# A change to a kernel

A Trainium2 kernel in Tile for eight cores. Each change is traced through the code before it is run; then its result is given, and at the end why.

## The inputs

From the reference program:

~~~python
kernel_name = 'mk_adj_preln_d4_adj_r2_d3ea9e'
~~~

The reference program's inputs, by name, type and shape, before any split over the cores:

~~~text
x: bfloat16 [8, 1024, 256]
adj: bfloat16 [8, 1024, 1024]
L0_gnn_Wq_w: bfloat16 [256, 256]
L0_gnn_Wq_b: bfloat16 [256]
L0_gnn_Wk_w: bfloat16 [256, 256]
L0_gnn_Wk_b: bfloat16 [256]
L0_gnn_Wv_w: bfloat16 [256, 256]
L0_gnn_Wv_b: bfloat16 [256]
L1_gnn_w: bfloat16 [256, 256]
L2_gnn_W: bfloat16 [256, 512]
L3_gnn_Wv: bfloat16 [256, 256]
L3_gnn_bv: bfloat16 [256]
L3_gnn_aw: bfloat16 [512, 1]
L3_gnn_ab: bfloat16 [1]
L3_gnn_Wk: bfloat16 [3, 256, 256]
L3_gnn_bk: bfloat16 [3, 256]
~~~

## The kernel

This version passes the check below.

~~~python
from concourse import mybir
from concourse.masks import make_identity
from concourse.libnrt import (
    PhysicalAddress,
    get_dma_mask_from_physical,
    logical_to_physical_core_id,
)
BF = mybir.dt.bfloat16
F32 = mybir.dt.float32
ALU = mybir.AluOpType
ACT = mybir.ActivationFunctionType
P = 128
NC = 8
D = 256
LN_EPS = 1e-5
SHARD = ("core_a", "core_b", "hbm")
def input_shard_spec():
    return {"x": (SHARD, None, None), "adj": (SHARD, None, None)}
def kernel(tc, ins, outs):
    nc = tc.nc
    out = outs[0]
    x, adj = ins["x"], ins["adj"]
    with (
        tc.sbuf_pool(name="sb", bufs=1) as sb,
        tc.sbuf_pool(name="wk", bufs=3) as wk,
        tc.psum_pool(name="ps", bufs=1) as ps,
        nc.allow_low_precision("bf16 matmul operands"),
        nc.allow_non_contiguous_dma("bias columns"),
    ):
        def mmtile(name):
            return ps.tile([P, 512], F32, name=name, tag="mm", bufs=4)
        def mmtile_bf(name):
            return ps.tile([P, 1024], BF, name=name, tag="mm", bufs=4)
        def acctile(name, w=512):
            return ps.tile([P, w], F32, name=name, tag="acc", bufs=4)
        V, S, G, T, SY = nc.vector, nc.scalar, nc.gpsimd, nc.tensor, nc.sync
        S.preload_act_table_set("natural_log_exp_and_others")
        order = tc.manual_schedule()
        order.__enter__()
        xin = [sb.tile([P, 2, D], BF, name=f"xin{g}") for g in range(4)]
        xr = x[0].rearrange("(c p) d -> p c d", p=P)
        wq = sb.tile([P, 2, D], BF, name="wq")
        wkk = sb.tile([P, 2, D], BF, name="wkk")
        bkc = sb.tile([P, 2], BF, name="bkc")
        bqc = sb.tile([P, 2], BF, name="bqc")
        adjn = [sb.tile([P, 1024], BF, name=f"adjn{c}") for c in range(NC)]
        wv = sb.tile([P, 2, D], BF, name="wv")
        bvb = sb.tile([P, D], BF, name="bvb")
        for g in range(2):
            SY.dma_start(out=xin[g][:], in_=xr[:, 2 * g:2 * g + 2, :])
        S.dma_start(out=wq[:], in_=ins["L0_gnn_Wq_w"][:].rearrange("(o p) d -> p o d", p=P))
        S.dma_start(out=wkk[:], in_=ins["L0_gnn_Wk_w"][:].rearrange("(o p) d -> p o d", p=P))
        for g in range(2, 4):
            SY.dma_start(out=xin[g][:], in_=xr[:, 2 * g:2 * g + 2, :])
        SY.dma_start(out=bqc[:], in_=ins["L0_gnn_Wq_b"][:].rearrange("(o p) -> p o", p=P))
        SY.dma_start(out=bkc[:], in_=ins["L0_gnn_Wk_b"][:].rearrange("(o p) -> p o", p=P))
        for c in range(4):
            SY.dma_start(out=adjn[c][:], in_=adj[0, c * P:(c + 1) * P, :])
        SY.dma_start(out=wv[:], in_=ins["L0_gnn_Wv_w"][:].rearrange("(o p) d -> p o d", p=P))
        SY.dma_start(out=bvb[:], in_=ins["L0_gnn_Wv_b"][:].unsqueeze(0).to_broadcast([P, D]))
        for c in range(4, NC):
            SY.dma_start(out=adjn[c][:], in_=adj[0, c * P:(c + 1) * P, :])
        ident = sb.tile([P, P], BF, name="ident")
        make_identity(nc, ident[:])
        w1 = sb.tile([P, 2, D], BF, name="w1")
        SY.dma_start(out=w1[:], in_=ins["L1_gnn_w"][:].rearrange("(f p) o -> p f o", p=P))
        w2 = sb.tile([P, 2, 512], BF, name="w2")
        SY.dma_start(out=w2[:], in_=ins["L2_gnn_W"][:].rearrange("(o p) f -> p o f", p=P))
        wk3 = sb.tile([P, 3, 2, D], BF, name="wk3")
        SY.dma_start(out=wk3[:].rearrange("p k f o -> p (k f) o"), in_=ins["L3_gnn_Wk"][:].rearrange("k (f p) o -> p (k f) o", p=P))
        u = sb.tile([P, 2, 2], F32, name="u")
        ub = sb.tile([P, 2], F32, name="ub")
        ubs = sb.tile([P, 4], F32, name="ubs")
        usf = sb.tile([P, 2, 3], F32, name="usf")
        ush = sb.tile([P, 2, 3], BF, name="ush")
        usl = sb.tile([P, 2, 3], BF, name="usl")
        ubh = sb.tile([P, 3], BF, name="ubh")
        ubl = sb.tile([P, 3], BF, name="ubl")
        u2b = sb.tile([P, 2, P], BF, name="u2b")
        bks = sb.tile([P, D], F32, name="bks")
        wv3 = sb.tile([P, 2, D], BF, name="wv3")
        awb = sb.tile([P, 512], BF, name="awb")
        bv3b = sb.tile([P, D], BF, name="bv3b")
        abb = sb.tile([P, 1], BF, name="abb")
        bk3 = sb.tile([P, 3, D], BF, name="bk3")
        G.dma_start(out=wv3[:], in_=ins["L3_gnn_Wv"][:].rearrange("(f p) o -> p f o", p=P))
        G.dma_start(out=awb[:], in_=ins["L3_gnn_aw"][:, :].rearrange("a b -> b a").to_broadcast([P, 512]))
        G.dma_start(out=bv3b[:], in_=ins["L3_gnn_bv"][:].unsqueeze(0).to_broadcast([P, D]))
        G.dma_start(out=abb[:], in_=ins["L3_gnn_ab"][:].unsqueeze(0).to_broadcast([P, 1]))
        for k in range(3):
            G.dma_start(out=bk3[:, k], in_=ins["L3_gnn_bk"][k:k + 1].to_broadcast([P, D]))
        epsc = sb.tile([P, 1], F32, name="epsc")
        V.memset(epsc[:], LN_EPS)
        ones = sb.tile([P, P], BF, name="ones")
        V.memset(ones[:], 1.0)
        vaug = sb.tile([P, NC, 257], BF, name="vaug")
        V.memset(vaug[:, :, 256:257], 1.0)
        g2 = sb.tile([P, NC, 257], BF, name="g2")
        V.memset(g2[:, :, 256:257], 1.0)
        wtile = sb.tile([P, 512], BF, name="wtile")
        V.memset(wtile[:], 1.0)
        def stats(xa, c0, tag):
            st = wk.tile([P, 2, 6], F32, name=f"st{tag}", tag="st")
            mv = wk.tile([P, 2, 2], F32, name=f"mv{tag}", tag="mv")
            for k in range(2):
                V.bn_stats(out=st[:, k, :], in_=xa[:, c0 + k, :])
            for k in range(2):
                V.bn_aggr(out=mv[:, k, :], in_=st[:, k, :])
            return mv
        def rsqrt(mv, tag):
            rstd = wk.tile([P, 2], F32, name=f"rstd{tag}", tag="rstd")
            lnv = wk.tile([P, 2], F32, name=f"lnv{tag}", tag="lnv")
            S.activation(out=lnv[:], in_=mv[:, :, 1], func=ACT.Ln, bias=epsc[:], scale=1.0)
            S.activation(out=rstd[:], in_=lnv[:], func=ACT.Exp, scale=-0.5)
            return rstd
        def norm(xa, c0, h, tag, dve=False):
            mv = stats(xa, c0, tag)
            yield
            nm = wk.tile([P, 2], F32, name=f"nm{tag}", tag="nm")
            G.tensor_scalar(out=nm[:], in0=mv[:, :, 0], scalar1=-1.0, scalar2=None, op0=ALU.mult)
            rstd = rsqrt(mv, tag)
            nmr = wk.tile([P, 2], F32, name=f"nmr{tag}", tag="nmr")
            G.tensor_tensor(out=nmr[:], in0=nm[:], in1=rstd[:], op=ALU.mult)
            yield
            if dve:
                V.tensor_scalar(out=h[:, c0 + 1, :], in0=xa[:, c0 + 1, :], scalar1=mv[:, 1, 0:1], scalar2=rstd[:, 1:2], op0=ALU.subtract, op1=ALU.mult)
            for k in range(1 if dve else 2):
                S.activation(out=h[:, c0 + k, :], in_=xa[:, c0 + k, :], func=ACT.Relu, bias=nmr[:, k:k + 1], scale=rstd[:, k:k + 1])
            yield
        h0 = sb.tile([P, NC, D], BF, name="h0", tag="h", bufs=2)
        h0T = [sb.tile([P, 2, 512], BF, name=f"h0T{g}", tag=f"hT{g}", bufs=2) for g in range(2)]
        def norm0(c0):
            g, b = c0 // 2, 0
            mv = stats(xin[g], b, f"a{c0}")
            rstd = rsqrt(mv, f"a{c0}")
            return lambda: [V.tensor_scalar(out=h0[:, c0 + k, :], in0=xin[g][:, b + k, :], scalar1=mv[:, k, 0:1], scalar2=rstd[:, k:k + 1], op0=ALU.subtract, op1=ALU.mult) for k in range(2)]
        def tr(h, c0, n, name):
            pt = mmtile_bf(name)
            for d in range(2):
                for k in range(n):
                    T.transpose(out=pt[:, (d * n + k) * P:(d * n + k + 1) * P], in_=h[:, c0 + k, d * P:(d + 1) * P], identity=ident[:])
            return pt[:, 0:2 * n * P].rearrange("p (d n) -> p d n", d=2)
        mt = sb.tile([P, 2, D], BF, name="mt")
        qk = sb.tile([P, 2], BF, name="qk")
        wvt = sb.tile([P, 2, D], BF, name="wvt")
        kb = sb.tile([P, 2], F32, name="kb")
        kpT = sb.tile([P, 2, 1024], BF, name="kpT")
        tk = sb.tile([P, NC], F32, name="tk")
        x0b = sb.tile([P, NC, D], F32, name="x0b", tag="xa")
        x1 = sb.tile([P, NC, D], F32, name="x1", tag="xb")
        h1 = sb.tile([P, NC, D], BF, name="h1", tag="h", bufs=2)
        adjT = [[sb.tile([P, 2, 512], BF, name=f"adjT{half}_{q}") for q in range(4)] for half in range(2)]
        def aT(mc, half):
            return adjT[half][mc // 2][:, mc % 2, :]
        def tr_adj(half, q, eng, acc=False):
            pa = ps.tile([P, 1024], BF, name=f"pa{half}{q}", tag="acc", bufs=4) if acc else mmtile_bf(f"pa{half}{q}")
            for m in range(2):
                mc = 2 * q + m
                for k in range(4):
                    T.transpose(out=pa[:, m * 512 + k * P:m * 512 + (k + 1) * P], in_=adjn[half * 4 + k][:, mc * P:(mc + 1) * P], identity=ident[:])
            src = pa[:].rearrange("p (m n) -> p m n", m=2)
            if eng == "v":
                V.tensor_copy(out=adjT[half][q][:], in_=src)
            else:
                S.copy(out=adjT[half][q][:], in_=src)
        def kprime(half, eng, between=None):
            pkp = {}
            for i in range(2):
                pkp[i] = mmtile(f"pkp{half}{i}")
                for d in range(2):
                    T.matmul(pkp[i][:], lhsT=mt[:, d, i * P:(i + 1) * P], rhs=h0T[half][:, d, :], start=(d == 0), stop=(d == 1))
            if between:
                between()
            for i in range(2):
                dst = kpT[:, i, half * 512:(half + 1) * 512]
                if eng[i] == "v":
                    V.tensor_scalar(out=dst, in0=pkp[i][:], scalar1=kb[:, i:i + 1], scalar2=None, op0=ALU.add)
                else:
                    S.activation(out=dst, in_=pkp[i][:], func=ACT.Identity, bias=kb[:, i:i + 1], scale=1.0)
        def keybias(half):
            pq = mmtile(f"pq{half}")
            for c in range(4):
                for d in range(2):
                    cc = half * 4 + c
                    T.matmul(pq[:, c:c + 1], lhsT=h0T[half][:, d, c * P:(c + 1) * P], rhs=qk[:, d:d + 1], start=(d == 0), stop=(d == 1))
            V.tensor_copy(out=tk[:, half * 4:half * 4 + 4], in_=pq[:, 0:4])
        def values(pr, eng):
            pv = mmtile(f"pv{pr}")
            for k in range(2):
                c = 2 * pr + k
                for d in range(2):
                    T.matmul(pv[:, k * 256:(k + 1) * 256], lhsT=h0T[c // 4][:, d, (c % 4) * P:(c % 4 + 1) * P], rhs=wvt[:, d, :], start=(d == 0), stop=(d == 1))
            src = pv[:].rearrange("p (c d) -> p c d", c=2)
            if eng == "v":
                V.tensor_copy(out=vaug[:, 2 * pr:2 * pr + 2, 0:256], in_=src)
            else:
                S.copy(out=vaug[:, 2 * pr:2 * pr + 2, 0:256], in_=src)
        deg = sb.tile([P, NC], F32, name="deg")
        part1 = sb.tile([P, 512], F32, name="part1")
        part2 = sb.tile([P, NC, D], F32, name="part2")
        def deg_g(c):
            G.tensor_tensor(out=part1[:], in0=adjn[c][:, 0:512], in1=adjn[c][:, 512:1024], op=ALU.add)
            G.tensor_tensor(out=part2[:, c, :], in0=part1[:, 0:256], in1=part1[:, 256:512], op=ALU.add)
        rdeg = sb.tile([P, NC], F32, name="rdeg")
        rdb = sb.tile([P, 1024], F32, name="rdb")
        dg = [sb.tile([P, P], BF, name=f"dg{c}") for c in range(NC)]
        prd = {}
        def degs(half):
            sl = slice(4 * half, 4 * half + 4)
            V.tensor_reduce(out=deg[:, sl], in_=part2[:, sl, :], op=ALU.add, axis=mybir.AxisListType.X)
            V.tensor_scalar(out=rdeg[:, sl], in0=deg[:, sl], scalar1=1e-6, scalar2=None, op0=ALU.max)
            V.reciprocal(out=rdeg[:, sl], in_=rdeg[:, sl])
        def diag(c, eng):
            if eng == "g":
                G.tensor_scalar(out=dg[c][:], in0=ident[:], scalar1=rdeg[:, c:c + 1], scalar2=None, op0=ALU.mult)
            else:
                S.activation(out=dg[c][:], in_=ident[:], func=ACT.Copy, scale=rdeg[:, c:c + 1])
        def degb_mm(half):
            prd[half] = mmtile(f"prd{half}")
            for k in range(4):
                T.matmul(prd[half][:, k * P:(k + 1) * P], lhsT=ones[:], rhs=dg[4 * half + k][:], start=True, stop=True)
        def degb_ev(half):
            V.tensor_copy(out=rdb[:, half * 512:(half + 1) * 512], in_=prd[half][:])
        wT = {}
        po = {}
        def score(half, k):
            pst = mmtile(f"ps{half}{k}")
            for d in range(2):
                T.matmul(pst[:], lhsT=kpT[:, d, k * P:(k + 1) * P], rhs=h0T[half][:, d, :], start=(d == 0), stop=(d == 1))
            ex = wk.tile([P, 512], BF, name=f"ex{half}{k}", tag="ex")
            S.activation(out=ex[:], in_=pst[:], func=ACT.Exp, bias=tk[:, k:k + 1], scale=1.0)
            w = wk.tile([P, 512], BF, name=f"w{half}{k}", tag="w", bufs=6)
            V.tensor_tensor(out=w[:], in0=ex[:], in1=aT(k, half), op=ALU.mult)
            wT[half, k] = w
        def pv_mm(half, i, k):
            if (half, i) not in po:
                po[half, i] = acctile(f"po{half}{i}", 257)
            T.matmul(po[half, i][:], lhsT=wT[half, k][:, i * P:(i + 1) * P], rhs=vaug[:, k, :], start=(k == 0), stop=(k == NC - 1))
        def pv(half, k):
            for i in range(4):
                pv_mm(half, i, k)
        rs0 = {}
        def epi0a(half, i):
            c = half * 4 + i
            rs0[c] = wk.tile([P, 1], F32, name=f"rs{c}", tag="rs", bufs=4)
            V.reciprocal(out=rs0[c][:], in_=po[half, i][:, 256:257])
        def epi0b(half, i):
            c = half * 4 + i
            V.scalar_tensor_tensor(out=x1[:, c, :], in0=po[half, i][:, 0:256], scalar=rs0[c][:], in1=x0b[:, c, :], op0=ALU.mult, op1=ALU.add)
        upr = [sb.tile([P, D], BF, name=f"upr{i}") for i in range(6)]
        def uprod(i):
            src, a = ((wv3[:, 0, :], wv3[:, 1, :], bv3b[:])[i // 2], i % 2)
            dst = ub[:, a:a + 1] if i >= 4 else u[:, i // 2, a:a + 1]
            V.scalar_tensor_tensor(out=upr[i][:], in0=src, scalar=1.0, in1=awb[:, a * 256:(a + 1) * 256], op0=ALU.mult, op1=ALU.mult, accum_out=dst)
        def ufin():
            V.tensor_tensor(out=ub[:, 1:2], in0=ub[:, 1:2], in1=abb[:], op=ALU.add)
            V.tensor_copy(out=ubs[:, 0:1], in_=ub[:, 0:1])
            V.tensor_scalar(out=ubs[:, 1:2], in0=ub[:, 0:1], scalar1=0.2, scalar2=None, op0=ALU.mult)
            V.tensor_copy(out=usf[:, :, 0], in_=u[:, :, 0])
            V.tensor_scalar(out=usf[:, :, 1], in0=u[:, :, 0], scalar1=0.2, scalar2=None, op0=ALU.mult)
            V.tensor_scalar(out=usf[:, :, 2], in0=u[:, :, 1], scalar1=-0.2, scalar2=None, op0=ALU.mult)
            V.tensor_scalar(out=ubs[:, 2:3], in0=ub[:, 1:2], scalar1=-0.2, scalar2=-27.631021, op0=ALU.mult, op1=ALU.add)
            V.tensor_scalar(out=ubs[:, 3:4], in0=ub[:, 1:2], scalar1=0.8, scalar2=None, op0=ALU.mult)
            V.tensor_copy(out=ush[:], in_=usf[:])
            V.tensor_copy(out=ubh[:], in_=ubs[:, 0:3])
            V.tensor_tensor(out=usl[:], in0=usf[:], in1=ush[:], op=ALU.subtract)
            V.tensor_tensor(out=ubl[:], in0=ubs[:, 0:3], in1=ubh[:], op=ALU.subtract)
            for f in range(2):
                V.tensor_scalar(out=u2b[:, f, :], in0=ones[:], scalar1=u[:, f, 1:2], scalar2=None, op0=ALU.mult)
        def h0_tr(half):
            pts = [ps.tile([P, 1024], BF, name=f"pt{half}{d}", tag="acc" if half == 0 else "mm", bufs=4) for d in range(2)]
            for d in range(2):
                for k in range(4):
                    T.transpose(out=pts[d][:, k * P:(k + 1) * P], in_=h0[:, 4 * half + k, d * P:(d + 1) * P], identity=ident[:])
            V.tensor_scalar(out=h0T[half][:, 0, :], in0=pts[0][:, 0:512], scalar1=0.0, scalar2=None, op0=ALU.max)
            S.activation(out=h0T[half][:, 1, :], in_=pts[1][:, 0:512], func=ACT.Relu)
        n0, n2 = norm0(0), norm0(2)
        warm = mmtile("warm")
        for i in range(9):
            T.matmul(warm[:], lhsT=ones[:], rhs=wtile[:], start=True, stop=True)
        for i in range(2):
            pm = mmtile(f"pm{i}")
            for o in range(2):
                T.matmul(pm[:, 0:256], lhsT=wkk[:, o, i * P:(i + 1) * P], rhs=wq[:, o, :], start=(o == 0), stop=(o == 1))
            S.copy(out=mt[:, i, :], in_=pm[:, 0:256])
        pk = mmtile("pk")
        def biascols():
            for i in range(2):
                for o in range(2):
                    T.matmul(pk[:, i:i + 1], lhsT=wq[:, o, i * P:(i + 1) * P], rhs=bkc[:, o:o + 1], start=(o == 0), stop=(o == 1))
                for o in range(2):
                    T.matmul(pk[:, 2 + i:3 + i], lhsT=wkk[:, o, i * P:(i + 1) * P], rhs=bqc[:, o:o + 1], start=(o == 0), stop=(o == 1))
            S.copy(out=kb[:], in_=pk[:, 0:2])
            S.copy(out=qk[:], in_=pk[:, 2:4])
        n0()
        n2()
        h0_tr(0)
        n4 = norm0(4)
        n6 = norm0(6)
        biascols()
        kprime(0, "sv")
        n4()
        n6()
        tr_adj(0, 0, "v", acc=True)
        keybias(0)
        score(0, 0)
        tr_adj(0, 1, "v", acc=True)
        score(0, 1)
        pvw = mmtile_bf("pvw")
        for o in range(2):
            for d in range(2):
                T.transpose(out=pvw[:, d * 256 + o * P:d * 256 + (o + 1) * P], in_=wv[:, o, d * P:(d + 1) * P], identity=ident[:])
        S.copy(out=wvt[:], in_=pvw[:, 0:512].rearrange("p (d o) -> p d o", d=2))
        h0_tr(1)
        score(0, 2)
        for c in range(NC):
            G.tensor_tensor(out=x0b[:, c, :], in0=xin[c // 2][:, c % 2, :], in1=bvb[:], op=ALU.add)
        G.tensor_tensor(out=bks[:], in0=bk3[:, 0, :], in1=bk3[:, 1, :], op=ALU.add)
        G.tensor_tensor(out=bks[:], in0=bks[:], in1=bk3[:, 2, :], op=ALU.add)
        values(0, "v")
        tr_adj(0, 2, "s", acc=True)
        kprime(1, "vs")
        values(1, "v")
        score(0, 3)
        for c in range(NC):
            deg_g(c)
        pv(0, 0)
        keybias(1)
        tr_adj(0, 3, "v")
        pv(0, 1)
        score(0, 4)
        values(2, "v")
        pv(0, 2)
        score(0, 5)
        uprod(0)
        uprod(1)
        pv(0, 3)
        values(3, "s")
        score(0, 6)
        uprod(2)
        uprod(3)
        pv(0, 4)
        score(0, 7)
        uprod(4)
        uprod(5)
        tr_adj(1, 0, "s")
        score(1, 0)
        def last(half):
            for i in range(4):
                for k in range(5, NC):
                    pv_mm(half, i, k)
                epi0a(half, i)
                if i:
                    epi0b(half, i - 1)
                if half and i == 2:
                    next(nb4)
            epi0b(half, 3)
        last(0)
        tr_adj(1, 1, "s")
        score(1, 1)
        score(1, 2)
        tr_adj(1, 2, "v")
        pv(1, 0)
        nb0 = norm(x1, 0, h1, "b0")
        nb2 = norm(x1, 2, h1, "b2")
        nb4 = norm(x1, 4, h1, "b4")
        nb6 = norm(x1, 6, h1, "b6")
        next(nb0)
        pv(1, 1)
        score(1, 3)
        next(nb0)
        pv(1, 2)
        tr_adj(1, 3, "v")
        score(1, 4)
        next(nb2)
        pv(1, 3)
        score(1, 5)
        next(nb0)
        pv(1, 4)
        score(1, 6)
        score(1, 7)
        next(nb2)
        next(nb2)
        w2t = sb.tile([P, 4, D], BF, name="w2t")
        pw2 = mmtile_bf("pw2")
        for f in range(4):
            for o in range(2):
                T.transpose(out=pw2[:, f * 256 + o * P:f * 256 + (o + 1) * P], in_=w2[:, o, f * P:(f + 1) * P], identity=ident[:])
        last(1)
        next(nb4)
        next(nb6)
        next(nb4)
        next(nb6)
        next(nb6)
        S.copy(out=w2t[:], in_=pw2[:].rearrange("p (f o) -> p f o", f=4))
        def agg(acc, h, half, mcs):
            for mc in mcs:
                for f in range(2):
                    T.matmul(acc[half][f][:], lhsT=h[:, mc, f * P:(f + 1) * P], rhs=aT(mc, half), start=(mc == 0), stop=(mc == NC - 1))
        x2 = sb.tile([P, NC, D], F32, name="x2", tag="xa")
        h2 = sb.tile([P, NC, D], BF, name="h2", tag="h", bufs=2)
        acc = [[acctile(f"ag1{half}{f}") for f in range(2)] for half in range(2)]
        ags = {}
        def ev1(half, eng="ss"):
            ag = wk.tile([P, 2, 512], BF, name=f"ag1s{half}", tag="ag", bufs=2)
            for f in range(2):
                (S.copy if eng[f] == "s" else V.tensor_copy)(out=ag[:, f, :], in_=acc[half][f][:])
            ags[half] = ag
        nn = {}
        def out1(half, pr):
            ag = ags[half]
            pw = mmtile(f"pw1{half}{pr}")
            for k in range(2):
                for f in range(2):
                    T.matmul(pw[:, k * 256:(k + 1) * 256], lhsT=ag[:, f, (2 * pr + k) * P:(2 * pr + k + 1) * P], rhs=w1[:, f, :], start=(f == 0), stop=(f == 1))
            c0 = half * 4 + pr * 2
            V.tensor_tensor(out=x2[:, c0:c0 + 2, :], in0=pw[:].rearrange("p (c d) -> p c d", c=2), in1=x1[:, c0:c0 + 2, :], op=ALU.add)
            nn[c0] = norm(x2, c0, h2, f"c{c0}")
            next(nn[c0])
        agg(acc, h1, 0, range(0, 4))
        agg(acc, h1, 1, range(0, 4))
        degs(0)
        degs(1)
        for c in range(4):
            diag(c, "g")
        agg(acc, h1, 0, range(4, 8))
        ev1(0, "sv")
        for c in range(4, 8):
            diag(c, "s")
        agg(acc, h1, 1, range(4, 6))
        out1(0, 0)
        out1(0, 1)
        agg(acc, h1, 1, range(6, 8))
        ev1(1, "ss")
        next(nn[0])
        next(nn[0])
        degb_mm(0)
        degb_mm(1)
        out1(1, 0)
        next(nn[2])
        next(nn[2])
        out1(1, 1)
        x3 = sb.tile([P, NC, D], F32, name="x3", tag="xb")
        h3 = sb.tile([P, NC, D], BF, name="h3", tag="h", bufs=2)
        h2T = [sb.tile([P, 2, 512], BF, name=f"h2T{g}", tag=f"hT{g}", bufs=2) for g in range(2)]
        acc = [[acctile(f"ag2{half}{f}") for f in range(2)] for half in range(2)]
        pw = {}
        def ev2(half):
            ag = wk.tile([P, 2, 512], BF, name=f"ag2s{half}", tag="ag", bufs=2)
            for f in range(2):
                V.tensor_tensor(out=ag[:, f, :], in0=acc[half][f][:], in1=rdb[:, half * 512:(half + 1) * 512], op=ALU.mult)
            ags[half] = ag
        def self2(p):
            pw[p] = mmtile(f"pw2{p}")
            for k in range(2):
                cc = 2 * p + k
                for f in range(2):
                    T.matmul(pw[p][:, k * 256:(k + 1) * 256], lhsT=h2T[cc // 4][:, f, (cc % 4) * P:(cc % 4 + 1) * P], rhs=w2t[:, f, :], start=(k == 0 and f == 0), stop=False, skip_group_check=True)
        def out2(p):
            for k in range(2):
                i = 2 * (p % 2) + k
                for f in range(2):
                    T.matmul(pw[p][:, k * 256:(k + 1) * 256], lhsT=ags[p // 2][:, f, i * P:(i + 1) * P], rhs=w2t[:, 2 + f, :], start=False, stop=(f == 1), skip_group_check=True)
            c0 = 2 * p
            V.scalar_tensor_tensor(out=x3[:, c0:c0 + 2, :], in0=pw[p][:].rearrange("p (c d) -> p c d", c=2), scalar=0.0, in1=x2[:, c0:c0 + 2, :], op0=ALU.max, op1=ALU.add)
            nn[c0] = norm(x3, c0, h3, f"d{c0}", dve=p > 0)
            next(nn[c0])
        def h2_tr(half):
            src = tr(h2, 4 * half, 4, f"ph2{half}")
            (S.copy if half else V.tensor_copy)(out=h2T[half][:], in_=src)
        next(nn[4])
        agg(acc, h2, 0, range(0, 2))
        agg(acc, h2, 1, range(0, 2))
        h2_tr(0)
        next(nn[4])
        next(nn[6])
        agg(acc, h2, 0, range(2, 4))
        agg(acc, h2, 1, range(2, 4))
        next(nn[6])
        degb_ev(0)
        degb_ev(1)
        ufin()
        agg(acc, h2, 0, range(4, 8))
        ev2(0)
        h3T = [sb.tile([P, 2, 256], BF, name=f"h3T{p}") for p in range(4)]
        gB = sb.tile([P, 1024], BF, name="gB")
        ec = [sb.tile([P, 4, 3], F32, name=f"ec{g}") for g in range(2)]
        z1 = sb.tile([P, NC, D], F32, name="z1", tag="xa")
        rsx = sb.tile([P, NC], F32, name="rsx")
        y = sb.tile([P, NC, D], BF, name="y")
        alT = [[sb.tile([P, 512], BF, name=f"al{half}_{j}") for j in range(NC)] for half in range(2)]
        def h3_tr(p, eng="s"):
            src = tr(h3, 2 * p, 2, f"ph3{p}")
            if eng == "s":
                S.activation(out=h3T[p][:], in_=src, func=ACT.Relu)
            else:
                V.tensor_scalar(out=h3T[p][:], in0=src, scalar1=0.0, scalar2=None, op0=ALU.max)
        def rowfac(half):
            pg = mmtile(f"pg{half}")
            for k in range(2):
                for f in range(2):
                    T.matmul(pg[:, k * 256:(k + 1) * 256], lhsT=u2b[:, f, :], rhs=h3T[2 * half + k][:, f, :], start=(f == 0), stop=(f == 1))
            S.activation(out=gB[:, half * 512:(half + 1) * 512], in_=pg[:], func=ACT.Exp, bias=ubs[:, 3:4], scale=0.8)
        def colfac(half):
            psc = ps.tile([P, 4, 3], F32, name=f"psc{half}", tag="mm", bufs=4)
            for c in range(4):
                cc = half * 4 + c
                for f in range(2):
                    for k, w in enumerate((ush, usl)):
                        T.matmul(psc[:, c, :], lhsT=h3T[cc // 2][:, f, (cc % 2) * P:(cc % 2 + 1) * P], rhs=w[:, f, :], start=(f == 0 and k == 0), stop=False)
                for k, w in enumerate((ubh, ubl)):
                    T.matmul(psc[:, c, :], lhsT=ones[0:1, :], rhs=w[0:1, :], start=False, stop=(k == 1))
            S.activation(out=ec[half][:], in_=psc[:], func=ACT.Exp)
        def alphas(todo):
            ts = []
            for n in range(len(todo) + 1):
                if n < len(todo):
                    half, j, eng = todo[n]
                    t = wk.tile([P, 512], BF, name=f"t{half}{j}", tag="t", bufs=4)
                    e = ec[j // 4][:, j % 4, :]
                    V.tensor_scalar(out=t[:], in0=gB[:, half * 512:(half + 1) * 512], scalar1=e[:, 0:1], scalar2=e[:, 1:2], op0=ALU.mult, op1=ALU.max)
                    ts.append(t)
                    if eng == "g":
                        G.tensor_tensor(out=alT[half][j][:], in0=t[:], in1=aT(j, half), op=ALU.mult)
                if n and todo[n - 1][2] == "v":
                    half, j, eng = todo[n - 1]
                    V.tensor_tensor(out=alT[half][j][:], in0=ts[n - 1][:], in1=aT(j, half), op=ALU.mult)
        pzs = {}
        def zprod(c):
            pz = acctile(f"pz{c}") if c < 4 else mmtile(f"pz{c}")
            for k in range(2):
                for f in range(2):
                    T.matmul(pz[:, k * 256:(k + 1) * 256], lhsT=h3T[c // 2][:, f, (c % 2) * P:(c % 2 + 1) * P], rhs=wk3[:, 2 - k, f, :], start=(f == 0), stop=(f == 1))
            pzs[c] = pz
        def zev(c):
            S.copy(out=g2[:, c, 0:256], in_=pzs[c][:, 0:256])
            S.copy(out=z1[:, c, :], in_=pzs[c][:, 256:512])
        pt1 = {}
        def hop1(c, js):
            if c not in pt1:
                pt1[c] = acctile(f"pt1{c}", 257)
            for j in js:
                T.matmul(pt1[c][:], lhsT=alT[c // 4][j][:, (c % 4) * P:(c % 4 + 1) * P], rhs=g2[:, j, :], start=(j == 1), stop=(j == 6))
        def yrow_a(cs):
            for c in cs:
                V.tensor_tensor(out=rsx[:, c:c + 1], in0=pt1[c][:, 256:257], in1=ec[c // 4][:, c % 4, 2:3], op=ALU.add)
            for c in cs:
                V.reciprocal(out=rsx[:, c:c + 1], in_=rsx[:, c:c + 1])
        def yrow_b(c):
            V.scalar_tensor_tensor(out=y[:, c, :], in0=pt1[c][:, 0:256], scalar=rsx[:, c:c + 1], in1=z1[:, c, :], op0=ALU.mult, op1=ALU.add)
        self2(0)
        h2_tr(1)
        out2(0)
        self2(1)
        out2(1)
        next(nn[0])
        next(nn[0])
        agg(acc, h2, 1, range(4, 8))
        ev2(1)
        next(nn[2])
        next(nn[2])
        self2(2)
        self2(3)
        h3_tr(0)
        out2(2)
        h3_tr(1)
        out2(3)
        zprod(0)
        rowfac(0)
        next(nn[4])
        next(nn[4])
        colfac(0)
        next(nn[6])
        zev(0)
        next(nn[6])
        zprod(1)
        h3_tr(2)
        zprod(2)
        alphas([(0, 0, "g"), (0, 1, "v"), (0, 2, "g"), (0, 3, "v")])
        h3_tr(3)
        zprod(3)
        zev(1)
        colfac(1)
        rowfac(1)
        zprod(4)
        zev(2)
        zev(3)
        zprod(5)
        zev(4)
        zprod(6)
        zev(5)
        zprod(7)
        zev(6)
        zev(7)
        alphas([(0, 4, "g"), (0, 5, "v"), (0, 6, "g"), (0, 7, "v"), (1, 0, "g")] + [(1, j, "g" if j in (2, 4) else "v") for j in range(1, 8)])
        for j in (1, 0, 3, 2, 5, 7, 4, 6):
            for c in range(4):
                hop1(c, [j])
        yrow_a(range(4))
        for c in range(4):
            yrow_b(c)
        for c in range(4, 8):
            hop1(c, (1, 0, 3, 2, 5, 7, 4, 6))
            yrow_a([c])
            yrow_b(c)
        outc = [sb.tile([P, D], BF, name=f"outc{c}") for c in range(NC)]
        land = [sb.tile([P, 8, D], BF, name=f"land{c}") for c in range(NC)]
        z0 = {}
        def zlast(c):
            pz = mmtile(f"pzz{c}")
            for f in range(2):
                T.matmul(pz[:, 0:256], lhsT=h3T[c // 2][:, f, (c % 2) * P:(c % 2 + 1) * P], rhs=wk3[:, 0, f, :], start=(f == 0), stop=(f == 1))
            z0[c] = wk.tile([P, D], F32, name=f"z0{c}", tag="z0")
            V.tensor_tensor(out=z0[c][:], in0=pz[:, 0:256], in1=bks[:], op=ALU.add)
        zlast(0)
        zlast(1)
        for c in range(NC):
            pt2 = acctile(f"pt2{c}", 256)
            for j in range(NC):
                T.matmul(pt2[:], lhsT=alT[c // 4][j][:, (c % 4) * P:(c % 4 + 1) * P], rhs=y[:, j, :], start=(j == 0), stop=(j == NC - 1))
            if c + 2 < NC:
                zlast(c + 2)
            hh = wk.tile([P, D], F32, name=f"hh{c}", tag="hh")
            V.scalar_tensor_tensor(out=hh[:], in0=pt2[:], scalar=rsx[:, c:c + 1], in1=z0[c][:], op0=ALU.mult, op1=ALU.add)
            V.scalar_tensor_tensor(out=outc[c][:], in0=hh[:], scalar=0.0, in1=x3[:, c, :], op0=ALU.max, op1=ALU.add)
        for c in range(NC):
            SY.dma_start(out=out[0, c * P:(c + 1) * P, :], in_=outc[c][:])
        order.__exit__(None, None, None)
        with tc.collective(replica_groups=[list(range(8))], shared_outs=[l[:] for l in land], sems=NC) as cc:
            for arm in tc.SwitchCoreId([mybir.EngineType.Pool]):
                r = arm.logical % 8
                def phys(rank, arm=arm, r=r):
                    return logical_to_physical_core_id(arm.logical - r + rank, arm.node_id_4, trn_type="TRN2")
                root = phys(0)
                if r == 0:
                    cc.wait_entry_barrier(synchronizes=[l[:] for l in land])
                    inc = sum(bin(get_dma_mask_from_physical(phys(s), root)).count("1") for s in range(1, 8))
                    for c in range(NC):
                        cc.wait_inc(cc.sems[c], inc, acquire=[land[c][:]])
                        nc.gpsimd.dma_start(out=out[1:8, c * P:(c + 1) * P, :].rearrange("r p d -> p r d"), in_=land[c][:, 1:8, :])
                else:
                    pa = PhysicalAddress.from_phys(root, node_id=arm.node_id_4)
                    mask = get_dma_mask_from_physical(arm.pa.phys, root)
                    for c in range(NC):
                        cc.remote_dma(land[c][:, r, :], outc[c][:], remote_sem=cc.sems[c], pid=pa.pnc, routing_id=pa.rid, dma_engine_mask=mask)
~~~

## The check

Each version is built for the chip and then run in the instruction-level simulator with its race detector on. The run must end, and the outputs must be finite and agree with the reference within bounds. A version can fail by a data race, a semaphore race, a deadlock, NaN or inf, wrong values, a read of memory that it has not written, or a refusal by the build. The simulator fills memory that was never written with NaN and refuses most reads of bytes that still belong to an earlier tile. Tile gives a tile its slot at its first write; tiles of one tag take their slots in the order in which the code first writes them, while other ready work may be reordered; a deadlock over slots is found when the kernel is built. The race detector takes semaphore waits and drains, with what follows from them, as order. Queue order serves between TensorE's matmuls and transposes, except in the row-tile case below; on another engine it does not order a compute instruction's write after an earlier compute instruction's read, whatever the distance. It also counts as data races, when nothing orders them, two engines on one PSUM bank and 32-partition quadrant, reads included; two matmuls from different row tiles of one tiling mode into one bank and quadrant; and two Pool instructions in which different Q7 cores both read or both write the same 16 partitions, the cores being counted from each operand's start partition. A wait on an engine's compute instruction covers its earlier compute instructions. Most reads of SBUF or PSUM bytes last written under another tensor's name are refused, padding included.

## Change 1, to the kernel above

~~~diff
--- before.py
+++ after.py
@@ -43,23 +43,25 @@
         wkk = sb.tile([P, 2, D], BF, name="wkk")
         bkc = sb.tile([P, 2], BF, name="bkc")
         bqc = sb.tile([P, 2], BF, name="bqc")
-        adjn = [sb.tile([P, 1024], BF, name=f"adjn{c}") for c in range(NC)]
+        adjn = [[sb.tile([P, 4, D], BF, name=f"adjn{half}{q}") for q in range(4)] for half in range(2)]
         wv = sb.tile([P, 2, D], BF, name="wv")
         bvb = sb.tile([P, D], BF, name="bvb")
-        for g in range(2):
-            SY.dma_start(out=xin[g][:], in_=xr[:, 2 * g:2 * g + 2, :])
+        def load_adj(half, q):
+            SY.dma_start(out=adjn[half][q][:], in_=adj[0, half * 512:(half + 1) * 512, q * D:(q + 1) * D].rearrange("(k p) m -> p k m", p=P))
         S.dma_start(out=wq[:], in_=ins["L0_gnn_Wq_w"][:].rearrange("(o p) d -> p o d", p=P))
         S.dma_start(out=wkk[:], in_=ins["L0_gnn_Wk_w"][:].rearrange("(o p) d -> p o d", p=P))
-        for g in range(2, 4):
+        S.dma_start(out=bqc[:], in_=ins["L0_gnn_Wq_b"][:].rearrange("(o p) -> p o", p=P))
+        S.dma_start(out=bkc[:], in_=ins["L0_gnn_Wk_b"][:].rearrange("(o p) -> p o", p=P))
+        for g in range(4):
             SY.dma_start(out=xin[g][:], in_=xr[:, 2 * g:2 * g + 2, :])
-        SY.dma_start(out=bqc[:], in_=ins["L0_gnn_Wq_b"][:].rearrange("(o p) -> p o", p=P))
-        SY.dma_start(out=bkc[:], in_=ins["L0_gnn_Wk_b"][:].rearrange("(o p) -> p o", p=P))
-        for c in range(4):
-            SY.dma_start(out=adjn[c][:], in_=adj[0, c * P:(c + 1) * P, :])
+        load_adj(0, 0)
+        load_adj(0, 1)
         SY.dma_start(out=wv[:], in_=ins["L0_gnn_Wv_w"][:].rearrange("(o p) d -> p o d", p=P))
+        load_adj(0, 2)
+        load_adj(0, 3)
         SY.dma_start(out=bvb[:], in_=ins["L0_gnn_Wv_b"][:].unsqueeze(0).to_broadcast([P, D]))
-        for c in range(4, NC):
-            SY.dma_start(out=adjn[c][:], in_=adj[0, c * P:(c + 1) * P, :])
+        for q in range(4):
+            load_adj(1, q)
         ident = sb.tile([P, P], BF, name="ident")
         make_identity(nc, ident[:])
         w1 = sb.tile([P, 2, D], BF, name="w1")
@@ -70,12 +72,8 @@
         SY.dma_start(out=wk3[:].rearrange("p k f o -> p (k f) o"), in_=ins["L3_gnn_Wk"][:].rearrange("k (f p) o -> p (k f) o", p=P))
         u = sb.tile([P, 2, 2], F32, name="u")
         ub = sb.tile([P, 2], F32, name="ub")
-        ubs = sb.tile([P, 4], F32, name="ubs")
-        usf = sb.tile([P, 2, 3], F32, name="usf")
+        ubs = sb.tile([P, 2], F32, name="ubs")
         ush = sb.tile([P, 2, 3], BF, name="ush")
-        usl = sb.tile([P, 2, 3], BF, name="usl")
-        ubh = sb.tile([P, 3], BF, name="ubh")
-        ubl = sb.tile([P, 3], BF, name="ubl")
         u2b = sb.tile([P, 2, P], BF, name="u2b")
         bks = sb.tile([P, D], F32, name="bks")
         wv3 = sb.tile([P, 2, D], BF, name="wv3")
@@ -155,9 +153,8 @@
         def tr_adj(half, q, eng, acc=False):
             pa = ps.tile([P, 1024], BF, name=f"pa{half}{q}", tag="acc", bufs=4) if acc else mmtile_bf(f"pa{half}{q}")
             for m in range(2):
-                mc = 2 * q + m
                 for k in range(4):
-                    T.transpose(out=pa[:, m * 512 + k * P:m * 512 + (k + 1) * P], in_=adjn[half * 4 + k][:, mc * P:(mc + 1) * P], identity=ident[:])
+                    T.transpose(out=pa[:, m * 512 + k * P:m * 512 + (k + 1) * P], in_=adjn[half][q][:, k, m * P:(m + 1) * P], identity=ident[:])
             src = pa[:].rearrange("p (m n) -> p m n", m=2)
             if eng == "v":
                 V.tensor_copy(out=adjT[half][q][:], in_=src)
@@ -196,18 +193,20 @@
             else:
                 S.copy(out=vaug[:, 2 * pr:2 * pr + 2, 0:256], in_=src)
         deg = sb.tile([P, NC], F32, name="deg")
-        part1 = sb.tile([P, 512], F32, name="part1")
-        part2 = sb.tile([P, NC, D], F32, name="part2")
-        def deg_g(c):
-            G.tensor_tensor(out=part1[:], in0=adjn[c][:, 0:512], in1=adjn[c][:, 512:1024], op=ALU.add)
-            G.tensor_tensor(out=part2[:, c, :], in0=part1[:, 0:256], in1=part1[:, 256:512], op=ALU.add)
+        part = [sb.tile([P, 4, D], F32, name=f"part{g}") for g in range(2)]
+        part1 = sb.tile([P, 4, D], F32, name="part1")
+        def deg_g(half):
+            a = adjn[half]
+            G.tensor_tensor(out=part[half][:], in0=a[0][:], in1=a[1][:], op=ALU.add)
+            G.tensor_tensor(out=part1[:], in0=a[2][:], in1=a[3][:], op=ALU.add)
+            G.tensor_tensor(out=part[half][:], in0=part[half][:], in1=part1[:], op=ALU.add)
         rdeg = sb.tile([P, NC], F32, name="rdeg")
         rdb = sb.tile([P, 1024], F32, name="rdb")
         dg = [sb.tile([P, P], BF, name=f"dg{c}") for c in range(NC)]
         prd = {}
         def degs(half):
             sl = slice(4 * half, 4 * half + 4)
-            V.tensor_reduce(out=deg[:, sl], in_=part2[:, sl, :], op=ALU.add, axis=mybir.AxisListType.X)
+            V.tensor_reduce(out=deg[:, sl], in_=part[half][:], op=ALU.add, axis=mybir.AxisListType.X)
             V.tensor_scalar(out=rdeg[:, sl], in0=deg[:, sl], scalar1=1e-6, scalar2=None, op0=ALU.max)
             V.reciprocal(out=rdeg[:, sl], in_=rdeg[:, sl])
         def diag(c, eng):
@@ -254,17 +253,12 @@
             V.scalar_tensor_tensor(out=upr[i][:], in0=src, scalar=1.0, in1=awb[:, a * 256:(a + 1) * 256], op0=ALU.mult, op1=ALU.mult, accum_out=dst)
         def ufin():
             V.tensor_tensor(out=ub[:, 1:2], in0=ub[:, 1:2], in1=abb[:], op=ALU.add)
-            V.tensor_copy(out=ubs[:, 0:1], in_=ub[:, 0:1])
-            V.tensor_scalar(out=ubs[:, 1:2], in0=ub[:, 0:1], scalar1=0.2, scalar2=None, op0=ALU.mult)
-            V.tensor_copy(out=usf[:, :, 0], in_=u[:, :, 0])
-            V.tensor_scalar(out=usf[:, :, 1], in0=u[:, :, 0], scalar1=0.2, scalar2=None, op0=ALU.mult)
-            V.tensor_scalar(out=usf[:, :, 2], in0=u[:, :, 1], scalar1=-0.2, scalar2=None, op0=ALU.mult)
-            V.tensor_scalar(out=ubs[:, 2:3], in0=ub[:, 1:2], scalar1=-0.2, scalar2=-27.631021, op0=ALU.mult, op1=ALU.add)
-            V.tensor_scalar(out=ubs[:, 3:4], in0=ub[:, 1:2], scalar1=0.8, scalar2=None, op0=ALU.mult)
-            V.tensor_copy(out=ush[:], in_=usf[:])
-            V.tensor_copy(out=ubh[:], in_=ubs[:, 0:3])
-            V.tensor_tensor(out=usl[:], in0=usf[:], in1=ush[:], op=ALU.subtract)
-            V.tensor_tensor(out=ubl[:], in0=ubs[:, 0:3], in1=ubh[:], op=ALU.subtract)
+            V.tensor_copy(out=ush[:, :, 0], in_=u[:, :, 0])
+            V.tensor_tensor(out=ub[:, 1:2], in0=ub[:, 1:2], in1=ub[:, 0:1], op=ALU.add)
+            V.tensor_scalar(out=ush[:, :, 1], in0=u[:, :, 0], scalar1=0.2, scalar2=None, op0=ALU.mult)
+            V.tensor_scalar(out=ush[:, :, 2], in0=u[:, :, 1], scalar1=-0.2, scalar2=None, op0=ALU.mult)
+            V.tensor_scalar(out=ubs[:, 0:1], in0=ub[:, 1:2], scalar1=0.8, scalar2=None, op0=ALU.mult)
+            V.tensor_scalar(out=ubs[:, 1:2], in0=ub[:, 1:2], scalar1=-0.2, scalar2=-27.631021, op0=ALU.mult, op1=ALU.add)
             for f in range(2):
                 V.tensor_scalar(out=u2b[:, f, :], in0=ones[:], scalar1=u[:, f, 1:2], scalar2=None, op0=ALU.mult)
         def h0_tr(half):
@@ -296,15 +290,15 @@
         n2()
         h0_tr(0)
         n4 = norm0(4)
-        n6 = norm0(6)
+        tr_adj(0, 0, "v", acc=True)
         biascols()
         kprime(0, "sv")
+        n6 = norm0(6)
         n4()
+        keybias(0)
+        tr_adj(0, 1, "v", acc=True)
+        score(0, 0)
         n6()
-        tr_adj(0, 0, "v", acc=True)
-        keybias(0)
-        score(0, 0)
-        tr_adj(0, 1, "v", acc=True)
         score(0, 1)
         pvw = mmtile_bf("pvw")
         for o in range(2):
@@ -322,8 +316,8 @@
         kprime(1, "vs")
         values(1, "v")
         score(0, 3)
-        for c in range(NC):
-            deg_g(c)
+        deg_g(0)
+        deg_g(1)
         pv(0, 0)
         keybias(1)
         tr_adj(0, 3, "v")
@@ -484,7 +478,8 @@
         ev2(0)
         h3T = [sb.tile([P, 2, 256], BF, name=f"h3T{p}") for p in range(4)]
         gB = sb.tile([P, 1024], BF, name="gB")
-        ec = [sb.tile([P, 4, 3], F32, name=f"ec{g}") for g in range(2)]
+        ec = [sb.tile([P, 4, 2], F32, name=f"ec{g}") for g in range(2)]
+        epi = [sb.tile([P, 4], F32, name=f"epi{g}") for g in range(2)]
         z1 = sb.tile([P, NC, D], F32, name="z1", tag="xa")
         rsx = sb.tile([P, NC], F32, name="rsx")
         y = sb.tile([P, NC, D], BF, name="y")
@@ -500,17 +495,15 @@
             for k in range(2):
                 for f in range(2):
                     T.matmul(pg[:, k * 256:(k + 1) * 256], lhsT=u2b[:, f, :], rhs=h3T[2 * half + k][:, f, :], start=(f == 0), stop=(f == 1))
-            S.activation(out=gB[:, half * 512:(half + 1) * 512], in_=pg[:], func=ACT.Exp, bias=ubs[:, 3:4], scale=0.8)
+            S.activation(out=gB[:, half * 512:(half + 1) * 512], in_=pg[:], func=ACT.Exp, bias=ubs[:, 0:1], scale=0.8)
         def colfac(half):
             psc = ps.tile([P, 4, 3], F32, name=f"psc{half}", tag="mm", bufs=4)
             for c in range(4):
                 cc = half * 4 + c
                 for f in range(2):
-                    for k, w in enumerate((ush, usl)):
-                        T.matmul(psc[:, c, :], lhsT=h3T[cc // 2][:, f, (cc % 2) * P:(cc % 2 + 1) * P], rhs=w[:, f, :], start=(f == 0 and k == 0), stop=False)
-                for k, w in enumerate((ubh, ubl)):
-                    T.matmul(psc[:, c, :], lhsT=ones[0:1, :], rhs=w[0:1, :], start=False, stop=(k == 1))
-            S.activation(out=ec[half][:], in_=psc[:], func=ACT.Exp)
+                    T.matmul(psc[:, c, :], lhsT=h3T[cc // 2][:, f, (cc % 2) * P:(cc % 2 + 1) * P], rhs=ush[:, f, :], start=(f == 0), stop=(f == 1))
+            S.activation(out=ec[half][:], in_=psc[:, :, 0:2], func=ACT.Exp)
+            S.activation(out=epi[half][:], in_=psc[:, :, 2], func=ACT.Exp, bias=ubs[:, 1:2])
         def alphas(todo):
             ts = []
             for n in range(len(todo) + 1):
@@ -538,12 +531,12 @@
         pt1 = {}
         def hop1(c, js):
             if c not in pt1:
-                pt1[c] = acctile(f"pt1{c}", 257)
+                pt1[c] = mmtile(f"pt1{c}")[:, 0:257] if c in (4, 5) else acctile(f"pt1{c}", 257)
             for j in js:
-                T.matmul(pt1[c][:], lhsT=alT[c // 4][j][:, (c % 4) * P:(c % 4 + 1) * P], rhs=g2[:, j, :], start=(j == 1), stop=(j == 6))
+                T.matmul(pt1[c][:, 0:257], lhsT=alT[c // 4][j][:, (c % 4) * P:(c % 4 + 1) * P], rhs=g2[:, j, :], start=(j == 1), stop=(j == 6))
         def yrow_a(cs):
             for c in cs:
-                V.tensor_tensor(out=rsx[:, c:c + 1], in0=pt1[c][:, 256:257], in1=ec[c // 4][:, c % 4, 2:3], op=ALU.add)
+                V.tensor_tensor(out=rsx[:, c:c + 1], in0=pt1[c][:, 256:257], in1=epi[c // 4][:, c % 4:c % 4 + 1], op=ALU.add)
             for c in cs:
                 V.reciprocal(out=rsx[:, c:c + 1], in_=rsx[:, c:c + 1])
         def yrow_b(c):
@@ -613,13 +606,12 @@
             z0[c] = wk.tile([P, D], F32, name=f"z0{c}", tag="z0")
             V.tensor_tensor(out=z0[c][:], in0=pz[:, 0:256], in1=bks[:], op=ALU.add)
         zlast(0)
-        zlast(1)
         for c in range(NC):
             pt2 = acctile(f"pt2{c}", 256)
             for j in range(NC):
                 T.matmul(pt2[:], lhsT=alT[c // 4][j][:, (c % 4) * P:(c % 4 + 1) * P], rhs=y[:, j, :], start=(j == 0), stop=(j == NC - 1))
-            if c + 2 < NC:
-                zlast(c + 2)
+            if c + 1 < NC:
+                zlast(c + 1)
             hh = wk.tile([P, D], F32, name=f"hh{c}", tag="hh")
             V.scalar_tensor_tensor(out=hh[:], in0=pt2[:], scalar=rsx[:, c:c + 1], in1=z0[c][:], op0=ALU.mult, op1=ALU.add)
             V.scalar_tensor_tensor(out=outc[c][:], in0=hh[:], scalar=0.0, in1=x3[:, c, :], op0=ALU.max, op1=ALU.add)
~~~

### Trace

**Step 1. The diff, hunk by hunk.**
- Loads: `adjn` becomes eight tiles `[P, 4, D]` indexed `[half][q]`. `load_adj` fills them on the SP queue, and `bqc`, `bkc` move to the ACT queue.
- Small tiles: `ubs` shrinks to two columns; `usf`, `usl`, `ubh`, `ubl` go.
- `tr_adj` indexes the new layout.
- Degrees: `part2` becomes `part[2]`, `part1` becomes `[P, 4, D]`, and `deg_g(half)` runs twice.
- `ufin` is rewritten, folding `ub[:, 0:1]` into `ub[:, 1:2]`.
- Early order: `tr_adj(0, 0)`, `norm0(6)`, `tr_adj(0, 1)`, `n6()` move.
- `ec` has two columns, `epi` is new, and `rowfac`, `colfac` and `yrow_a` follow.
- `hop1`: `pt14` and `pt15` take tag "mm".
- `zlast` runs one ahead instead of two.

**Step 2. Adjacency layout.**
Does each transpose still read the same block? The load takes rows `half*512:(half+1)*512`, columns `q*D:(q+1)*D`, viewed "(k p) m -> p k m". Tile (half, q) therefore holds row 512·half+128k+p and column 256q+m at [p, k, m].
First trip: `adjn[0][0][:, 0, 0:128]` is rows 0–127, columns 0–127; the old form was `adjn[0][:, 0:128]`. Middle: half 0, q 2, m 1, k 3 gives rows 384–511, columns 640–767; old `mc`=5, the same. Last: half 1, q 3, m 1, k 3 gives rows 896–1023, columns 896–1023; old `mc`=7. All eight tiles are loaded: (0,0) to (0,3) singly, (1,0) to (1,3) by the loop. The DMA destination has its partitions in dim 0 and 512-byte runs.

**Step 3. Degrees.**
`a[0]+a[1]` goes to `part[half]`, `a[2]+a[3]` to `part1`, and their sum in place to `part[half]`, all `[P, 4, 256]`. `tensor_reduce` over X leaves `[P, 4]` into `deg[:, sl]`, one value per row chunk 4·half+k over all 1024 columns. Correct.
Is rewriting `part1` in half 1 a race against the third add of half 0? These are Tile-tracked tiles, so Tile emits the wait for that write after read. Every operand starts at partition 0, so each Q7 core keeps its own 16 partitions. The in-place add reads and writes the same element in the same order. No GpSimd operand is in PSUM.

**Step 4. SBUF space.**
`part1` grows from 2048 to 4096 bytes, so the total is added, tiles padded to 32 bytes.
xin 4096, wq and wkk 2048, biases 64, adjn 16384, wv 1024, bvb 512, ident 256: 24384. w1 1024, w2 2048, wk3 3072, four small 128, u2b 512, bks 1024, wv3 1024, awb 1024, bv3b 512, abb 32, bk3 1536: 36320. epsc 32, ones 256, vaug and g2 8256, wtile 1024: 45888. Tags h and hT 16384: 62272. mt, wvt 2048, qk, kb, tk 96, kpT 4096: 68512. xa, xb 16384, adjT 16384: 101280. deg 32, part 8192, part1 4096, rdeg 32, rdb 4096, dg 2048, upr 3072: 122848. w2t 2048, h3T 4096, gB 2048, ec and epi 128, rsx 32, y 4096, alT 16384: 151680. outc 4096, land 32768: 188544.
wk: st 192, mv, rstd, lnv, nm, nmr 480, ex 3072, w 6144, rs 128, ag 4096, t 4096, z0 3072, hh 3072: 24352.
Total 212896. The Trainium skill's SBUF page leaves about 208 KiB (224 less 16 of descriptor scratch), or 212992. It lies right at that limit on this count. Whether the builder sets aside further constants is not in the printed code; this stays a residual risk.

**Step 5. Factor algebra.**
Old: `gB`=exp(0.8(r+b1)), e0=exp(c+b0), e1=exp(0.2(c+b0)). The maximum is the leaky exponential divided by exp(0.2(r+b1)).
New: `ub[:, 1:2]` becomes b1+`abb`, then plus b0. `gB`=exp(0.8(r+B)), e0=exp(c), e1=exp(0.2c): the same leaky exponential divided by exp(0.2(r+B)), with B the full bias. The guard `epi`=exp(−0.2r−0.2B−27.631021) is 1e-12 under the same division. Consistent.
`ubs[:, 0:1]` holds 0.8B and feeds `rowfac`; `ubs[:, 1:2]` feeds `colfac`. Both are written in `ufin` before either call. All three columns of `ush` are written.
Does dropping `usl` and `ubl` cost too much? The column logits now carry bf16 rounding of `u`, relative 2^-9, comparable to `u2b`, already bf16 in the passing code. The resulting logit errors enter normalised weights. The Trainium skill does not give the check's bounds, but the scale is that of the bf16 `alT`.

**Step 6. `colfac` in PSUM.**
For each c the pair f=0 (start), f=1 (stop) completes before the next c starts. A later start clears the bank's written-bits, yet earlier columns are finished and their data stay, as the PSUM page says. Two ACT reads follow: `psc[:, :, 0:2]` is `[P, 4, 2]` matching `ec`, and `psc[:, :, 2]` is `[P, 4]` matching `epi`. `yrow_a` reads `epi[c//4][:, c%4:c%4+1]`, written for c=0, 4 and 7 alike. The second operand is SBUF, so only one input comes from PSUM.

**Step 7. Early order and slots.**
Could mv/rstd run out at three? n0 and n2 are used before `norm0(4)`; `norm0(6)` is then held with n4: two live.
"acc" order: pt00, pt01, pa00, pa01, pa02, po00 to po03, as before. "mm": warm, pm0, pm1, pk, pkp00, pkp01, pq0, ps00, also as before. `score(0, 0)` needs `adjT[0][0]`, copied by VectorE earlier. `h0_tr(1)` follows `n6()`. `tr_adj(0, 0)` waits on its load, `ident` and a free slot. No cycle arises.

**Step 8. `pt14`, `pt15` on "mm".**
Slots before them are pz4 to pz7, whose last readers are `zev(4)` to `zev(7)`, already earlier on ACT. Trip c=4: pt14 takes one, c=5: pt15; c=6, 7 take "acc" after `yrow_b(0)`, `yrow_b(1)` free slots. `pzz0` takes a third "mm" slot. Each is a 2 KiB bank; 257 columns fit. `[:, 0:257]` and `[:, 256:257]` stay in range. Start at j=1, stop at j=6 match the js order.

**Step 9. `zlast`.**
`zlast(0)` precedes the loop. Trip 0 writes z01 before reading z00; trip 6 writes z07; trip 7 adds none. At most two of three z0 slots are live.

**Step 10. Weighing.**
No ordering, index or algebra fault was found. The riskiest new access is the enlarged `part1` against SBUF space, 212896 against about 208 KiB, with next to no margin; the next is the loss of `usl`. If it fails, a space refusal by the build is likeliest, then values. The forecast is that it should pass.

Verdict before the run: it passes the check (chance of passing: 76 in 100).

### Result

The version deadlocked.

~~~text
concourse.bass_interp.DeadlockException: Deadlock detected!
Tile part1_203 (needed by I-437, InstTensorTensor from kernel.py::200) is waiting for a slot of tag 'part1' (without tag= or offset=, a tile's tag is its name) of pool 'sb' (bufs=1); all of that tag's slots are held by part1_204.
If the tiles on a line above must be live at the same time, raise bufs= for their tag or give some of them another tag.
Core 0, ins I-438, InstTensorTensor from kernel.py::201 deadlocked waiting for instruction I-437, InstTensorTensor from kernel.py::200 to start in instruction I-438
Core 0, ins I-439, InstTensorTensor from kernel.py::202 deadlocked waiting for instruction I-437, InstTensorTensor from kernel.py::200 to complete in instruction I-439
Core 0, ins I-439, InstTensorTensor from kernel.py::202 deadlocked waiting for instruction I-438, InstTensorTensor from kernel.py::201 to complete in instruction I-439
Core 0, ins I-631, InstTensorScalarPtr from kernel.py::118 deadlocked waiting for instruction I-439, InstTensorTensor from kernel.py::202 to start in instruction I-631
Core 0, ins I-637, InstTensorTensor from kernel.py::121 deadlocked waiting for instruction I-631, InstTensorScalarPtr from kernel.py::118 to complete in instruction I-637
Core 0, ins I-676, InstActivation from kernel.py::126 deadlocked waiting for instruction I-637, InstTensorTensor from kernel.py::121 to complete in instruction I-676
Core 0, ins I-677, InstActivation from kernel.py::126 deadlocked waiting for instruction I-637, InstTensorTensor from kernel.py::121 to complete in instruction I-677
Core 0, ins I-677, InstActivation from kernel.py::126 deadlocked waiting for instruction I-676, InstActivation from kernel.py::126 to start in instruction I-677
Core 0, ins I-686, InstActivation from kernel.py::230 deadlocked waiting for instruction I-677, InstActivation from kernel.py::126 to start in instruction I-686
Core 0, ins I-688, InstTensorTensor from kernel.py::232 
~~~

## Trying a fix

The message says that part1_203 needs the only slot of tag 'part1' for I-437, and that part1_204 holds it. The comprehension name=f"part{g}" names `part[1]` "part1", and the scratch added after it has name="part1" too. Without tag= both take that tag in `sb`, bufs=1. `deg_g(0)` writes the scratch first. In `deg_g(1)` the add into `part[1]`, I-437, needs the slot before I-438 and I-439, the scratch's last uses, have run; they wait for I-437. The later lines follow from it, and the last is cut. The scratch needs another tag. A fresh one brings back step 4's total, of which the clash kept 4096 bytes shared: 212896 against about 208 KiB. `rdb` has the same size and is first written later. No other printed `sb` names collide.

~~~diff
--- before.py
+++ after.py
@@ -195,5 +195,5 @@
         deg = sb.tile([P, NC], F32, name="deg")
         part = [sb.tile([P, 4, D], F32, name=f"part{g}") for g in range(2)]
-        part1 = sb.tile([P, 4, D], F32, name="part1")
+        part1 = sb.tile([P, 4, D], F32, name="dsum", tag="rdb")
         def deg_g(half):
             a = adjn[half]
~~~

`part[1]` now has its tag alone. The scratch's last read, in `deg_g(1)`, comes before `degs`, the diagonals and `degb_ev(0)`, the first write of `rdb`, so that slot passes on without a cycle. The count stays at 208800 bytes, below 210976 for the passing kernel. What remains is what the deadlock hid: the bf16 column factors without `usl` and the new PSUM slot order. Neither shows a fault on reading, so a pass is likely. Chance of passing: 88 in 100.

The patched version passed the check.

The pass confirms that the clash of tags was the whole deadlock, and that the bf16 column factors and the new PSUM order hold in the check; the patched version was not run on a chip. It cures the fault for the check and keeps all of the change. Lending the scratch `rdb`'s slot adds no order: `degs(1)` reads what the scratch's last reader writes, and `degb_ev(0)` comes after `degs(1)` on VectorE's queue. Step 4's total was already 212896: a fresh tag would raise the 208800 bytes of the clashing version to it. A fresh tag would also break the cycle (no run tested it).

## Why change 1 failed

The message gives the deciding rule: without `tag=` or `offset=`, a tile's tag is its name, and a pool with bufs=1 has one slot for it unless the tile passes a `bufs=` of its own. Tiles that are live together then wait on each other.

Before the change the two buffers were named "part1" and "part2", with no generated list, so each had a slot of its own.

On a chip. The build stops while the instructions are being ordered, so no program exists and nothing reaches a chip.

On a chip. The build stops while the instructions are being ordered, so no program exists and nothing reaches a chip.

The trace in hindsight. Step 3 went wrong. It treated `part[half]` and `part1` as separate storage and closed the rewrite with "These are Tile-tracked tiles, so Tile emits the wait for that write after read", without expanding `f"part{g}"` at g=1 and comparing the result with the name on the next line.

Step 7's "No cycle arises" rested on the "acc" and "mm" tags and the live norm tiles; the `sb` tags that the same diff created were not walked.

Step 4 charged part 8192 and part1 4096, as three buffers. Under the shared tag there were two slots of 4096, so the total of 212896 was not the real one. Its other terms add up as written. Step 10 therefore ranked a space refusal first and did not name deadlock. The loss of `usl`, which it also feared, is still in the patched version and does not fail the check.

When a change adds tiles with generated names to a `bufs=1` pool, expand every f-string and compare the results with the other names and tags there: without `tag=`, `offset=` or a larger `bufs=` of their own, equal names share one slot, and two tiles that must be live together then deadlock.
